# A change to a kernel

A Trainium2 kernel in raw Bass. Each change is traced through the code before it is run; then its result is given, and at the end why.

## The inputs

From the reference program:

~~~python
kernel_name = 'mk_prb_d1_jaxref_r4_42e5b3'
~~~

The reference program's inputs, by name, type and shape:

~~~text
L0_attn_x: float32 [8, 512, 256]
L0_attn_in_proj_w: float32 [512, 256]
L0_attn_in_proj_b: float32 [512]
L0_attn_conv_w: float32 [256, 1, 4]
L0_attn_conv_b: float32 [256]
L0_attn_bc_w: float32 [32, 256]
L0_attn_bc_b: float32 [32]
L0_attn_dt_w: float32 [256, 256]
L0_attn_dt_b: float32 [256]
L0_attn_A_log: float32 [256, 16]
L0_attn_D: float32 [256]
L0_attn_out_w: float32 [256, 256]
L0_attn_out_b: float32 [256]
L0_attn_ln_g: float32 [256]
L0_attn_ln_b: float32 [256]
L0_ffn_rw1: float32 [256, 256]
L0_ffn_rb1: float32 [256]
L0_ffn_rw2: float32 [256, 8]
L0_ffn_rb2: float32 [8]
L0_ffn_we1: float32 [8, 256, 1024]
L0_ffn_be1: float32 [8, 1024]
L0_ffn_we2: float32 [8, 1024, 256]
L0_ffn_be2: float32 [8, 256]
~~~

## The kernel

This version passes the check below. Parts that the changes do not touch are left out, as marked.

~~~python
from contextlib import ExitStack
import concourse.bass as bass
from concourse import mybir
from concourse.alu_op_type import AluOpType as ALU
ACT = mybir.ActivationFunctionType
AX = mybir.AxisListType
F32 = mybir.dt.float32
BF16 = mybir.dt.bfloat16
I32 = mybir.dt.int32
P = 128
B, L, D = 8, 512, 256
KD = D // P
NST, TAPS = 16, 4
E, H, TOPK = 8, 1024, 2
KH = H // P
TOK = B * L
TT = TOK // P
TB = L // P
EPS = 1e-5
MT = TOPK * TOK // P + E - 1
STEPS = 9
assert STEPS * B - 1 == MT
MC = MT + 3
PARTS = 96
BW = H + D
WBUF = 3
RING = 4
DECAYS = 4
# ... lines 29 to 31 left out
C_INB, C_CW, C_CB, C_DTB, C_D, C_AL, C_RB1, C_BCB, NCOL = 0, 4, 12, 14, 16, 18, 50, 52, 53
NBC = 2 * NST
W_IN, W_BC, W_DT, W_OUT, NW = 0, 512, 544, 800, 1056
# ... lines 35 to 37 left out
def build(nc, x, cols, rows, wmix, wroute, brows, we1, we2, consts, constb, out):
    ctx = ExitStack()
    with ctx:
        def sb(name, shape, dt=F32):
            return ctx.enter_context(nc.sbuf_tensor(name, shape, dt))
        def sem(name):
            return ctx.enter_context(nc.semaphore(name))
# ... lines 45 to 56 left out
        col = sb("col", [P, NCOL])
# ... lines 58 to 63 left out
        gid = sb("gid", [P, MC], I32)
# ... lines 65 to 69 left out
        ring = sb("ring", [P, RING, KD, L])
        da = sb("da", [P, DECAYS, KD, L])
        xx = sb("xx", [P, 2, KD, L])
        xnt, xc = xx[:, 0, :, :], xx[:, 1, :, :]
        gd = sb("gd", [P, 2, KD, L])
        gs, dtt = gd[:, 0, :, :], gd[:, 1, :, :]
        xs = sb("xs", [P, KD, L + TAPS - 1])
        sp = sb("sp", [P, KD, L])
        bcs = sp[0:NBC, 1, :]
        y = sb("y", [P, KD, L])
# ... lines 80 to 82 left out
        rep = sb("rep", [P, REPS, 2, L])
# ... lines 84 to 93 left out
        def rsqrt_part(dve, n, res, var, ti, tf, done, c):
            if n > 0:
                dve.wait_ge(done, c + n)
            if n == 0:
                dve.tensor_scalar(var, var, EPS, None, ALU.add).then_inc(done, 1)
            elif n == 1:
                dve.tensor_single_scalar(ti, var.bitcast(I32), 1, ALU.logical_shift_right).then_inc(done, 1)
            elif n == 2:
                dve.tensor_scalar(res.bitcast(I32), ti, -1.0, float(0x5F3759DF), ALU.mult, ALU.add).then_inc(done, 1)
            elif n % 3 == 0:
                dve.tensor_tensor(tf, res, res, ALU.mult).then_inc(done, 1)
            elif n % 3 == 1:
                dve.scalar_tensor_tensor(tf, tf, -0.5, var, ALU.mult, ALU.mult).then_inc(done, 1)
            else:
                dve.scalar_tensor_tensor(res, tf, 1.5, res, ALU.add, ALU.mult).then_inc(done, 1)
# ... lines 109 to 114 left out
        s_w1 = [sem(f"s_w1_{q}") for q in range(WBUF)]
# ... lines 116 to 118 left out
        xnb = [da[:, q, :, :].rearrange("p k (j f) -> p (k j) f", j=2) for q in range(2)]
# ... lines 120 to 130 left out
        xtb = [xnt, xc]
# ... lines 132 to 139 left out
        nslot_big = w1s[:, WBUF - 1, 0, 0:E * MC]
# ... lines 141 to 147 left out
        s_xn_stored = [sem(f"s_xn_stored{q}") for q in range(2)]
# ... lines 149 to 167 left out
        with nc.Block() as block:
            @block.sync
            def _(sync):
# ... lines 171 to 175 left out
                def store(h, q):
                    sync.wait_ge(s_xn, h * 8 + 4 * q + 4)
                    sync.dma_start(xn_v[h * 2 + q], xnb[q]).then_inc(s_xn_stored[q], 16)
# ... lines 179 to 184 left out
            def _(pool):
                for r in range(3):
                    pool.dma_start(spare[32 * r:32 * r + 32, :], brows).then_inc(s_bias_in, 16)
                for i in range(0, B // 2):
                    for q in range(2):
                        n = i * 2 + q
                        xa = xall[:, bass.ts(n, TB), :]
# ... lines 192 to 194 left out
                        pool.tensor_tensor(xa, xa, xnb[q], ALU.add).then_inc(s_residual, 1)
# ... lines 196 to 200 left out
                def link(ins):
                    n[0] += 1
                    ins.then_inc(s_bias_step, 1)
                    pool.wait_ge(s_bias_step, n[0])
                for r in range(3):
                    rows_e = stage1[32 * r:32 * r + E, :]
                    link(pool.tensor_tensor(rows_e, rows_e, rowb[32 * r:32 * r + E, 0:D], ALU.add))
# ... lines 208 to 216 left out
            def _(dve):
# ... lines 218 to 224 left out
                def invert(g):
                    first, last = groups[g]
                    at = slice(first * TB, (last + 1) * TB)
                    dve.wait_ge(s_meanvar, (last + 1) * TB)
                    rsqrt(dve, rstd1[:, at], mv1[:, at, 1], ti1[:, at], tf1[:, at], s_rsqrt, g * RSQ)
                def norm(h, q):
                    if h > 0:
                        dve.wait_ge(s_xn_stored[q], h * 16)
                        dve.wait_ge(s_turned, (h * 2 + q) * 2 - 2)
                        dve.wait_ge(s_residual, h * 2 + q - 1)
                    for j in range(TB):
                        t = (h * 2 + q) * TB + j
                        dve.tensor_scalar(xnb[q][:, j, :], xall[:, t, :], mv1[:, t, 0:1], rstd1[:, t:t + 1],
                                          ALU.subtract, ALU.mult).then_inc(s_xn, 1)
# ... lines 239 to 295 left out
            def _(act):
                act.dma_start(ident[:, :], consts[:, K_ID:K_ID + P]).then_inc(s_const, 16)
                act.dma_start(wr, wroute).then_inc(s_const, 16)
                act.dma_start(col[:, :], cols).then_inc(s_const, 16)
# ... lines 300 to 302 left out
                def copy_xt(h, q):
                    act.wait_ge(s_xt_stored[q], h * 16)
                    for k in range(KD):
                        act.wait_ge(s_turned, h * 4 + 2 * q + k + 1)
                        act.activation(xtb[q][:, k, :], psum[f"up{k}"][:, :], ACT.Copy).then_inc(s_xt_copied, 1)
                def hidden(h, q):
                    for m in range(KD):
                        act.wait_ge(s_route_mm, h * 4 + 2 * q + m + 1)
                        act.activation(rv[q][:, m, :], psum[f"tr{m}"][:, :], ACT.Silu,
                                       bias=col[:, C_RB1 + m:C_RB1 + m + 1]).then_inc(s_route_hidden, 1)
                def copy_logits(h, q):
                    act.wait_ge(s_logits_mm, h * 2 + q + 1)
                    act.activation(logit[:, bass.ts(h * 2 + q, TB), :],
                                   psum["yx"][:, 0:TB * E].rearrange("p (j e) -> p j e", e=E),
                                   ACT.Copy).then_inc(s_logits, 1)
                act.wait_ge(s_const, 48)
                act.activation(scrap[:, 0:1], col[:, 0:1], ACT.Silu).then_inc(s_logits, 1)
                copy_xt(0, 0)
                copy_xt(0, 1)
                hidden(0, 0)
# ... lines 323 to 326 left out
                for i in range(0, B // 2 - 1):
                    copy_xt(i + 1, 0)
                    hidden(i, 1)
                    copy_logits(i, 0)
                    copy_xt(i + 1, 1)
                    hidden(i + 1, 0)
                    copy_logits(i, 1)
                hidden(B // 2 - 1, 1)
# ... lines 335 to 340 left out
        k_iota, k_j = ks[:, K_IOTA - P:K_J - P], ks[:, K_J - P:K_128 - P]
        k_128, k_rst = ks[:, K_128 - P:K_RST - P], ks[:, K_RST - P:K_TOK - P]
        k_tok, k_pad = ks[:, K_TOK - P:K_PAD - P], ks[:, K_PAD - P:NK - P]
        both = th[:, P:2 * P].bitcast(BF16)
        KT = TOPK * TT
        pv = th[:, 256:1024].rearrange("p (n c) -> p n c", c=KT)
        slotf, af, bf, idv, wv, l01, e2 = (pv[:, i, :] for i in range(7))
        sloti, ai, bi = (pv[:, i, :].bitcast(I32) for i in range(7, 10))
        em = pv[:, 10, :]
        cnt, nt, sinc, st = em[:, 0:8], em[:, 8:16], em[:, 16:24], em[:, 24:32]
        st128, unit = em[:, 32:40], em[:, 40:48]
# ... lines 352 to 361 stand in the diff
        s_counts = sem("s_counts")
        s_values = sem("s_values")
        s_pos_onehot = sem("s_pos_onehot")
        s_ids_in = sem("s_ids_in")
# ... lines 366 to 372 stand in the diff
        s_sum = sem("s_sum")
        s_scanned = sem("s_scanned")
        s_a = sem("s_a")
        s_pad = sem("s_pad")
        s_xnt = sem("s_xnt")
        s_xtok = sem("s_xtok")
        s_fr_ready = sem("s_fr_ready")
        s_fr_read = sem("s_fr_read")
        s_tap0 = sem("s_tap0")
        s_taps = sem("s_taps")
# ... lines 383 to 386 left out
        s_conv = sem("s_conv")
# ... lines 388 to 407 left out
        s_hidden = sem("s_hidden")
        s_down_ready = sem("s_down_ready")
        s_weighed = sem("s_weighed")
        s_scattered = sem("s_scattered")
        CT = KD * (TAPS - 1)
        IN = 8
# ... lines 414 to 425 stand in the diff
        front = {use: n for n, use in enumerate(uses)}
        def positive(n):
            return not isinstance(n, int) or n > 0
        with nc.Block() as block:
            @block.sync
            def _(sync):
                def load_xnt(b):
                    sync.wait_ge(s_fr_ready, front["gate", b - 1, 1] + 1)
# ... lines 434 to 446 left out
                def load_w1(b, i):
                    j, q = b * STEPS + i, i % WBUF
                    e = sync.value_load(te_i[0:1, bass.ds(j, 1)], min_val=0, max_val=E - 1)
                    if positive(b) or i >= WBUF:
                        sync.wait_ge(s_up_ready, j * 2 - 2 * WBUF + 2)
                    sync.dma_start(w1s[:, q, :, :],
                                   we1[bass.ds(e, 1)].rearrange("o (k p) h -> p (o k) h", p=P)).then_inc(s_w1[q], 16)
                def store_bc(b):
                    if b == 0:
                        sync.wait_ge(s_first_read, 1)
                    else:
                        sync.wait_ge(s_fr_read, front["bc", b, 0] + 1)
# ... lines 459 to 468 left out
                for i in range(WBUF):
                    load_w1(0, i)
                store_bc(0)
                sync.wait_ge(s_tables, 2)
                for g in range(REPS):
                    load_rep(g)
                sync.dma_start(xtok[:, :, :], xn_v[0]).then_inc(s_xtok, 16)
                for b in range(B):
# ... lines 477 to 488 stand in the diff
                            load_xtok(b)
# ... lines 490 to 496 stand in the diff
                                            bass.IndirectOffsetOnAxis(ap=gid[:, j:j + 1], axis=0)).then_inc(s_gathered[j % 2], 16)
                def scatter(s, b, i):
                    if s > 0:
                        pool.wait_ge(s_scattered, s * 16)
                    if i == 5:
                        pool.wait_ge(s_out_rows, (b + B) * 16)
                    pool.wait_ge(s_weighed, s + 1)
                    pool.indirect_dma_start(out[:, :], bass.IndirectOffsetOnAxis(ap=sid[:, s:s + 1], axis=0), yo[:, :], None,
                                            bounds_check=TOK - 1, oob_is_err=False,
                                            compute_op=ALU.add).then_inc(s_scattered, 16)
                def add_state(b, i, r):
# ... lines 508 to 513 left out
                    pool.tensor_tensor(y[:, :, :], y[:, :, :], ring[:, g % RING, :, :],
                                       ALU.add).then_inc(s_sum, 1)
                def gated(b):
                    pool.wait_ge(s_sum, (b + 1) * NST)
                    pool.wait_ge(s_fr_read, front["gate", b, 1] + 1)
                    pool.tensor_tensor(y[:, :, :], y[:, :, :], gs[:, :, :], ALU.mult).then_inc(s_y_gated, 1)
                def add_eps(b):
                    var = mv[:, :, 1]
                    pool.wait_ge(s_ln_meanvar, (b + 1) * TB)
                    pool.tensor_scalar(var, var, EPS, None, ALU.add).then_inc(s_ln_eps, 1)
                def newton(b):
                    pool.wait_ge(s_ln_seed, b + 1)
                    pool.wait_ge(s_ln_eps, b + 1)
                    pool.tensor_tensor(rt_t[:, :], rstd[:, :], rstd[:, :], ALU.mult).then_inc(s_ln_newton, 1)
                    pool.wait_ge(s_ln_newton, b * 6 + 1)
                    pool.tensor_tensor(rt_t[:, :], rt_t[:, :], mv[:, :, 1], ALU.mult).then_inc(s_ln_newton, 1)
                    pool.wait_ge(s_ln_newton, b * 6 + 2)
                    pool.tensor_scalar(rt_t[:, :], rt_t[:, :], -0.5, 1.5, ALU.mult, ALU.add).then_inc(s_ln_newton, 1)
                    pool.wait_ge(s_ln_newton, b * 6 + 3)
                    pool.tensor_tensor(rstd[:, :], rt_t[:, :], rstd[:, :], ALU.mult).then_inc(s_ln_newton, 1)
                    pool.wait_ge(s_ln_newton, b * 6 + 4)
                    pool.tensor_tensor(rt_t[:, :], mv[:, :, 0], rstd[:, :], ALU.mult).then_inc(s_ln_newton, 1)
                    pool.wait_ge(s_ln_newton, b * 6 + 5)
                    pool.tensor_scalar(rt_t[:, :], rt_t[:, :], -1.0, None, ALU.mult).then_inc(s_ln_newton, 1)
                def finish(b):
                    pool.wait_ge(s_ln_normed, (b + 1) * TB)
                    pool.tensor_tensor(xtok[:, :, :], xtok[:, :, :],
                                       gam[:, :].unsqueeze(1).to_broadcast([P, TB, D]), ALU.mult).then_inc(s_ln_scaled, 1)
                def add_out(b, tiles, scaled):
                    pool.wait_ge(s_scattered, tiles * 16)
                    pool.wait_ge(s_ln_scaled, scaled)
                    pool.dma_start(out_v[b], xtok[:, :, :], accum_op=ALU.add).then_inc(s_out_rows, 16)
                def step(b, i, prev=None, last=False):
                    s = b * STEPS + i
                    if s + 3 < MT:
# ... lines 549 to 551 left out
                    if not (last and i == STEPS - 1):
                        scatter(s, b, i)
                    if i == 2 and prev is not None:
                        add_eps(prev)
                    if i == 3 and prev is not None:
                        newton(prev)
                    if i < IN and not (last and i == IN - 1):
                        add_state(b, i, 1)
                    if i == IN - 1 and not last:
                        gated(b)
# ... lines 562 to 580 stand in the diff
                    for i in range(STEPS):
                        step(b, i, prev=b - 1 if b > 0 else None, last=b == B - 1)
                pool.wait_ge(s_scattered, MT * 16)
                for half in range(2):
                    pool.wait_ge(s_last_scaled[half], 2)
                    pool.dma_start(out_v[B - 1][:, 2 * half:2 * half + 2, :], xtok[:, 2 * half:2 * half + 2, :],
                                   accum_op=ALU.add).then_inc(s_out_rows, 16)
                for q in range(2):
                    pool.wait_ge(s_gathered[q], 16 * ((MT + 1 - q) // 2))
                pool.wait_ge(s_scattered, 16 * MT)
                pool.wait_ge(s_out_rows, 16 * (2 * B + 1))
            @block.scalar
            def _(act):
                act.activation(aneg, aneg, ACT.Exp).then_inc(s_a, 1)
                def conv_in(b, m, f):
# ... lines 596 to 598 left out
                    act.activation(xsv[:, m, :], psum["fr"][:, :], ACT.Identity,
                                   bias=col[:, C_INB + m:C_INB + m + 1]).then_inc(s_fr_read, 1)
# ... lines 601 to 605 left out
                    w = C_CW + TAPS * m
                    act.activation(xc[:, m, :], xs[:, m, 0:L], ACT.Identity, scale=col[:, w:w + 1],
                                   bias=col[:, C_CB + m:C_CB + m + 1]).then_inc(s_tap0, 1)
                def gate_in(b, m, f):
                    if positive(b) and m == 0:
                        act.wait_ge(s_y_gated, b)
                    act.wait_ge(s_fr_ready, f + 1)
                    act.activation(gs[:, m, :], psum["fr"][:, :], ACT.Silu,
                                   bias=col[:, C_INB + KD + m:C_INB + KD + m + 1]).then_inc(s_fr_read, 1)
                def conv_act(b):
                    act.wait_ge(s_taps, (b + 1) * CT)
                    for m in range(KD):
                        act.activation(xc[:, m, :], xc[:, m, :], ACT.Silu).then_inc(s_conv, 1)
                def first_bc():
                    act.wait_ge(s_first_mm, 1)
                    act.wait_ge(s_link, 1)
                    act.wait_ge(s_bias_step, 3)
                    act.activation(bcs, psum[FIRST[0]][0:NBC, :], ACT.Identity,
                                   bias=col[0:NBC, C_BCB:C_BCB + 1]).then_inc(s_first_read, 1)
                def first_dt(m):
# ... lines 626 to 628 left out
                    act.activation(sp[:, m, :], psum[FIRST[m + 1]][:, :], ACT.Abs,
                                   bias=col[:, C_DTB + m:C_DTB + m + 1]).then_inc(s_softplus, 1)
                    act.activation(xsv[:, m, :], psum[FIRST[m + 1]][:, :], ACT.Identity,
                                   bias=col[:, C_DTB + m:C_DTB + m + 1]).then_inc(s_first_read, 1)
                def bc_in(b, f):
                    act.wait_ge(s_fr_ready, f + 1)
                    act.wait_ge(s_dt, b)
                    act.activation(bcs, psum["fr"][0:NBC, :], ACT.Identity,
                                   bias=col[0:NBC, C_BCB:C_BCB + 1]).then_inc(s_fr_read, 1)
                def dt_in(b, m, f):
# ... lines 639 to 641 left out
                    act.activation(sp[:, m, :], psum["fr"][:, :], ACT.Abs,
                                   bias=col[:, C_DTB + m:C_DTB + m + 1]).then_inc(s_softplus, 1)
                    act.activation(xsv[:, m, :], psum["fr"][:, :], ACT.Identity,
                                   bias=col[:, C_DTB + m:C_DTB + m + 1]).then_inc(s_fr_read, 1)
                def exp_dt(b):
                    act.wait_ge(s_softplus, b * 4 + 2)
                    act.activation(sp[:, :, :], sp[:, :, :], ACT.Exp, scale=-1.0).then_inc(s_softplus, 1)
# ... lines 649 to 651 left out
                def start_sum(b):
                    if b > 0:
                        act.wait_ge(s_fr_ready, front["out", b - 1, 1] + 1)
                    else:
                        act.wait_ge(s_tables, 2)
                    act.wait_ge(s_conv, (b + 1) * KD)
                    for m in range(KD):
                        act.activation(y[:, m, :], xc[:, m, :], ACT.Copy, scale=col[:, C_D + m:C_D + m + 1]).then_inc(s_y_start, 1)
                def decay(b, i, r):
# ... lines 661 to 664 left out
                    for k in range(KD):
                        n = i * NU + r
                        act.activation(da[:, g % DECAYS, k, 1:], dtt[:, k, 1:], ACT.Exp,
                                       scale=aneg[:, k, n:n + 1]).then_inc(s_decay, 1)
                def copy_x(j):
                    act.wait_ge(s_x_turned, j + 1)
# ... lines 671 to 686 stand in the diff
                    if n >= 4:
                        act.wait_ge(s_table, n - 3)
                    act.activation(scrap[:, n % 4:n % 4 + 1], col[:, 0:1], func).then_inc(s_table, 1)
                    tables[0] += 1
                def hidden(j, h):
                    act.wait_ge(s_up_ready, j * 2 + h + 1)
                    if h == 0 and j >= HBUF:
                        act.wait_ge(s_down_ready, j - HBUF + 1)
                    act.activation(ht[:, j % HBUF, 4 * h:4 * h + 4, :],
                                   psum[f"up{h}"][:, :].rearrange("p (k c) -> p k c", c=P),
                                   ACT.Silu).then_inc(s_hidden, 1)
                def weigh(j):
# ... lines 699 to 701 left out
                    act.activation(yo[:, :], yx_y, ACT.Copy, scale=wslot[:, bass.ds(j, 1)]).then_inc(s_weighed, 1)
# ... lines 703 to 705 left out
                def seed_exp(b):
                    act.wait_ge(s_ln_log, b + 1)
                    act.activation(rstd[:, :], rt_l[:, :], ACT.Exp, scale=-0.5).then_inc(s_ln_seed, 1)
                def normalise(b):
                    act.wait_ge(s_ln_newton, b * 6 + 6)
                    for j in range(TB):
                        act.activation(xtok[:, j, :], xtok[:, j, :], ACT.Identity, scale=rstd[:, j:j + 1],
                                       bias=rt_t[:, j:j + 1]).then_inc(s_ln_normed, 1)
                def step(b, i):
                    s = b * STEPS + i
                    prepare = b < B - 1
                    if i + 1 < IN and s > 0:
                        decay(b, i + 1, 0)
                    if i == 7 and prepare:
                        ln_dt(b + 1)
                    if s + 1 < MT:
# ... lines 722 to 728 stand in the diff
                    if i in (2, 3) and prepare:
                        conv_in(b + 1, i - 2, front["in", b + 1, i - 2])
                    if i == 4 and prepare:
                        conv_act(b + 1)
                    if i == 5 and prepare:
                        bc_in(b + 1, front["bc", b + 1, 0])
                        dt_in(b + 1, 0, front["dt", b + 1, 0])
                    if i == 6 and prepare:
                        dt_in(b + 1, 1, front["dt", b + 1, 1])
                    if i == 3 and b > 0:
                        seed_root(b - 1)
                    table_of(ACT.Exp)
                    if i == 3 and b > 0:
                        seed_exp(b - 1)
                    if s + 2 < MT:
                        copy_x(s + 2)
                    if i + 1 < IN:
                        decay(b, i + 1, 1)
                    if i == 8 and prepare:
                        for r in range(NU):
                            decay(b + 1, 0, r)
                    if s < MT:
                        weigh(s)
                    if i == 4 and b > 0:
# ... lines 753 to 784 stand in the diff
                act.wait_ge(s_ln_rsqrt, RSQ)
                for j in (0, 1):
                    act.wait_ge(s_last_centred, j + 1)
                    act.activation(xtok[:, j, :], xtok[:, j, :], ACT.Copy, scale=rstd[:, j:j + 1]).then_inc(s_last_scaled[0], 1)
            @block.vector
            def _(dve):
                dve.memset(xs[:, :, 0:TAPS - 1], 0.0).then_inc(s_pad, 1)
                dve.wait_ge(s_a, 1)
                dve.tensor_scalar(aneg, aneg, -1.0, None, ALU.mult).then_inc(s_a, 1)
                dve.wait_ge(s_pad, 1)
                def tap(b, m, t):
                    if t == 1:
                        dve.wait_ge(s_tap0, b * KD + m + 1)
                    else:
                        dve.wait_ge(s_taps, b * CT + (TAPS - 1) * m + t - 1)
                    w = C_CW + TAPS * m + t
                    dve.scalar_tensor_tensor(xc[:, m, :], xs[:, m, t:t + L], col[:, w:w + 1], xc[:, m, :],
                                             ALU.mult, ALU.add).then_inc(s_taps, 1)
                def inputs(b):
# ... lines 804 to 806 left out
                    dve.scalar_tensor_tensor(dtt[:, :, :], xsv, 0.0, sp[:, :, :], ALU.max, ALU.add).then_inc(s_dt, 1)
                    dve.wait_ge(s_dt, b + 1)
                    dve.wait_ge(s_conv, (b + 1) * KD)
                    dve.tensor_tensor(u[:, :, :], xc, dtt[:, :, :], ALU.mult).then_inc(s_dtx, 1)
                def times_b(g):
# ... lines 812 to 816 left out
                    dve.tensor_tensor(drive[:, :, :], u[:, :, :],
                                      rep[:, g % REPS, 0:1, :].to_broadcast([P, KD, L]), ALU.mult).then_inc(s_times_b, 1)
                def scan(g):
# ... lines 820 to 822 left out
                    dve.tensor_tensor_scan(states, da[:, g % DECAYS, :, :].rearrange("p k l -> p (k l)"), states, 0.0,
                                           ALU.mult, ALU.add).then_inc(s_scanned, 1)
                def times_c(g):
# ... lines 826 to 828 left out
                    dve.tensor_tensor(ring[:, g % RING, :, :], drive[:, :, :],
                                      rep[:, g % REPS, 1:2, :].to_broadcast([P, KD, L]), ALU.mult).then_inc(s_times_c, 1)
                def gated(b):
                    dve.wait_ge(s_sum, (b + 1) * NST)
                    dve.wait_ge(s_fr_read, front["gate", b, 1] + 1)
                    dve.tensor_tensor(y[:, :, :], y[:, :, :], gs[:, :, :], ALU.mult).then_inc(s_y_gated, 1)
                def add_xn(b, half):
                    if half == 0:
                        dve.wait_ge(s_xtok, b * 16 + 16)
                    dve.wait_ge(s_fr_ready, front["out", b, half] + 1)
                    two = xtok[:, 2 * half:2 * half + 2, :]
                    dve.tensor_tensor(two, two, psum["fr"][:, :].rearrange("p (j d) -> p j d", j=2), ALU.add).then_inc(s_fr_read, 1)
                def statistics(b, j):
                    if j % 2 == 0:
                        dve.wait_ge(s_fr_read, front["out", b, j // 2] + 1)
# ... lines 844 to 856 left out
                def between(b, i, k):
# ... lines 858 to 866 left out
                    if i in (2, 3) and k >= 5 and b < B - 1:
                        tap(b + 1, i - 2, k - 4)
# ... lines 869 to 879 left out
                def link(ins):
                    steps[0] += 1
                    ins.then_inc(s_link, 1)
# ... lines 883 to 885 left out
                link(dve.tensor_tensor(lg, logit.rearrange("p t e -> p e t"),
                                       rowb[:, D:D + E].unsqueeze(2).to_broadcast([P, E, TT]), ALU.add))
                index = k_iota[:, 0:E].unsqueeze(2).to_broadcast([P, E, TT])
                def largest(of, top, k):
                    best = af[:, k * TT:(k + 1) * TT]
                    link(dve.tensor_reduce(best, of.rearrange("p e t -> p t e"), AX.X, ALU.max))
                    link(dve.tensor_tensor(beats, of, best.unsqueeze(1).to_broadcast([P, E, TT]), ALU.is_equal))
                    link(dve.scalar_tensor_tensor(tmp, index, -float(E), beats, ALU.add, ALU.mult))
                    link(dve.tensor_reduce(bf[:, 0:TT], tmp.rearrange("p e t -> p t e"), AX.X, ALU.min))
                    link(dve.scalar_tensor_tensor(top, index, -float(E),
                                                  bf[:, 0:TT].unsqueeze(1).to_broadcast([P, E, TT]), ALU.add, ALU.is_equal))
                largest(lg, top0, 0)
                link(dve.scalar_tensor_tensor(rank, top0, -3.0e38, lg, ALU.mult, ALU.add))
                largest(rank, top1, 1)
                dve.tensor_tensor(both.rearrange("p (e t) -> p e t", e=E), top0, top1, ALU.add).then_inc(s_both, 1)
                dve.tensor_tensor(l01[:, 0:TT], af[:, TT:2 * TT], af[:, 0:TT], ALU.subtract).then_inc(s_diff, 1)
                dve.wait_ge(s_counts, 2)
                tot = psum["totals"][:, 0:256]
                link(dve.tensor_tensor_scan(incl.rearrange("p e t -> p (e t)"), k_rst, tot, 0.0, ALU.mult, ALU.add))
                link(dve.tensor_tensor(slot, incl, tot.rearrange("p (e t) -> p e t", e=E), ALU.subtract))
                link(dve.tensor_copy(cnt, incl[:, :, TT - 1]))
                link(dve.tensor_tensor(tmp, cnt.unsqueeze(2).to_broadcast([P, E, TT]),
                                       k_128.unsqueeze(1).to_broadcast([P, E, TT]), ALU.is_gt))
                link(dve.tensor_reduce(nt, tmp, AX.X, ALU.add))
                link(dve.memset(unit, 1.0))
                link(dve.tensor_tensor_scan(sinc, unit, nt, 0.0, ALU.mult, ALU.add))
                link(dve.tensor_tensor(st, sinc, nt, ALU.subtract))
                link(dve.tensor_scalar(st128, st, float(P), None, ALU.mult))
                link(dve.tensor_tensor(slot, slot, psum["before"][:, 0:256].rearrange("p (e t) -> p e t", e=E), ALU.add))
                link(dve.tensor_tensor(slot, slot, st128.unsqueeze(2).to_broadcast([P, E, TT]), ALU.add))
                for k, top in enumerate((top0, top1)):
                    link(dve.tensor_tensor(tmp, top, slot, ALU.mult))
                    link(dve.tensor_reduce(slotf[:, k * TT:(k + 1) * TT], tmp.rearrange("p e t -> p t e"), AX.X, ALU.add))
# ... lines 919 to 921 left out
                link(dve.tensor_copy(af, ai))
                link(dve.tensor_copy(bf, bi))
                link(dve.tensor_tensor(idv.rearrange("p (k t) -> p k t", k=TOPK),
                                       k_tok.unsqueeze(1).to_broadcast([P, TOPK, TT]),
                                       bf.rearrange("p (k t) -> p k t", k=TOPK), ALU.subtract))
                dve.wait_ge(s_exp2, 1)
                link(dve.tensor_scalar(l01[:, TT:2 * TT], e2[:, 0:TT], 1.0, None, ALU.add))
                link(dve.reciprocal(wv[:, 0:TT], l01[:, TT:2 * TT]))
                dve.tensor_tensor(wv[:, TT:2 * TT], e2[:, 0:TT], wv[:, 0:TT], ALU.mult).then_inc(s_values, 1)
# ... lines 931 to 966 stand in the diff
                    inputs(b)
                    for i in range(IN):
                        step(b, i)
                for g in (B * NST - 2, B * NST - 1):
                    dve.wait_ge(s_times_c, g + 1)
                    dve.wait_ge(s_sum, g)
                    dve.tensor_tensor(y[:, :, :], y[:, :, :], ring[:, g % RING, :, :], ALU.add).then_inc(s_sum, 1)
                dve.wait_ge(s_sum, B * NST)
                dve.wait_ge(s_fr_read, front["gate", B - 1, 1] + 1)
                for half in range(2):
                    at = slice(half * L // 2, (half + 1) * L // 2)
                    dve.tensor_tensor(y[:, :, at], y[:, :, at], gs[:, :, at], ALU.mult).then_inc(s_y_gated, 1)
                def last_sum(j):
                    dve.wait_ge(s_last_out, j + 1)
                    dve.tensor_tensor(xtok[:, j, :], xtok[:, j, :], psum[LAST[j]][:, 0:D], ALU.add).then_inc(s_last_sum, 1)
# ... lines 982 to 987 left out
                def last_centre(j):
                    dve.wait_ge(s_ln_meanvar, (B - 1) * TB + j + 1)
                    dve.scalar_tensor_tensor(xtok[:, j, :], xtok[:, j, :], mv[:, j, 0:1], gam[:, :],
                                             ALU.subtract, ALU.mult).then_inc(s_last_centred, 1)
# ... lines 992 to 1006 left out
                for j in (2, 3):
                    dve.wait_ge(s_last_centred, j + 1)
                    dve.tensor_scalar(xtok[:, j, :], xtok[:, j, :], rstd[:, j:j + 1], None, ALU.mult).then_inc(s_last_scaled[1], 1)
            @block.tensor
            def _(pe):
                def project(at, rows_out, f, src):
                    if positive(f):
                        pe.wait_ge(s_fr_read, f)
                    for k in range(KD):
                        mm = pe.matmul(psum["fr"][0:rows_out, :], wm[:, k, at:at + rows_out], src[:, k, :],
                                       start=(k == 0), stop=(k == KD - 1))
                    mm.then_inc(s_fr_ready, 1)
                def proj_in(b, m, f):
                    if m == 0:
                        pe.wait_ge(s_xnt, b * 16 + 16)
                    project(W_IN + m * P, P, f, xnt)
                def proj_bc(b, f):
                    pe.wait_ge(s_conv, b * KD + KD)
                    project(W_BC, NBC, f, xc)
                def proj_dt(m, f):
                    project(W_DT + m * P, P, f, xc)
                def proj_out(b, half):
                    pe.wait_ge(s_y_gated, b + 1)
                    pe.wait_ge(s_fr_read, front["out", b, half])
                    for c in range(2):
                        j = 2 * half + c
                        dst = psum["fr"][:, c * D:(c + 1) * D]
                        pe.matmul(dst, sel[:, E:E + 1].to_broadcast([PARTS, P]), bpart[:, H:BW],
# ... lines 1035 to 1039 left out
                def last_out(j):
                    pe.wait_ge(s_y_gated, B + j // 2)
                    if j == 0:
                        pe.wait_ge(s_fr_read, front["out", B - 2, 1] + 3)
                    if j in (1, 2):
                        pe.wait_ge(s_hidden, 2 * MT)
                    if j == 3:
                        pe.wait_ge(s_weighed, MT)
                    dst = psum[LAST[j]][:, 0:D]
                    pe.matmul(dst, sel[:, E:E + 1].to_broadcast([PARTS, P]), bpart[:, H:BW], start=True, stop=False)
# ... lines 1050 to 1060 left out
                def expert(j):
                    return pe.value_load(te_i[0:1, bass.ds(j, 1)], min_val=0, max_val=E - 1)
                def up(b, i, e, h):
                    j, q = b * STEPS + i, i % WBUF
                    if h == 0:
                        pe.wait_ge(s_x_copied, j + 1)
                        pe.wait_ge(s_w1[q], b * (16 * STEPS // WBUF) + 16 * (i // WBUF) + 16)
# ... lines 1068 to 1070 left out
                    pe.matmul(bank[:, :], bup[:, bass.ds(e, 1), :],
                              sel[:, 4 * h:4 * h + 4].unsqueeze(2).to_broadcast([PARTS, 4, P]),
                              start=True, stop=False)
                    for c in range(4):
                        at = (4 * h + c) * P
                        for k in range(KD):
                            mm = pe.matmul(bank[:, c * P:(c + 1) * P], w1s[:, q, k, at:at + P], xgt[:, k, :],
                                           start=False, stop=(c == 3 and k == KD - 1))
                    mm.then_inc(s_up_ready, 1)
                def down(j, e, half):
                    if half == 0:
# ... lines 1082 to 1085 left out
                        pe.matmul(yx_y, sel[:, bass.ds(e, 1)].to_broadcast([PARTS, P]), bpart[:, H:BW],
                                  start=True, stop=False)
                    pe.wait_ge(s_hidden, j * 2 + half + 1)
                    for k in range(half * KH // 2, (half + 1) * KH // 2):
                        mm = pe.matmul(yx_y, ht[:, j % HBUF, k, :], w2[:, bass.ds(e, 1), k, :], start=False, stop=(k == KH - 1))
                    if half == 1:
                        mm.then_inc(s_down_ready, 1)
                def step(b, i, e, e_next):
                    s = b * STEPS + i
                    prepare = b < B - 1
                    if s + 1 < MT:
# ... lines 1097 to 1099 left out
                    if i in (2, 3) and prepare:
                        proj_in(b + 1, i - 2, front["in", b + 1, i - 2])
                    if i == 5 and prepare:
                        proj_bc(b + 1, front["bc", b + 1, 0])
                    if i == 6 and prepare:
                        proj_dt(1, front["dt", b + 1, 1])
# ... lines 1106 to 1112 stand in the diff
                    if s < MT:
                        down(s, e, 0)
# ... lines 1115 to 1121 stand in the diff
                    return e_next, e_after
                pe.wait_ge(s_wmix, 16)
                proj_in(0, 0, 0)
                pe.wait_ge(s_both, 1)
# ... lines 1126 to 1138 stand in the diff
                def first(bank, at, rows_out):
                    for k in range(KD):
                        mm = pe.matmul(psum[bank][0:rows_out, :], wm[:, k, at:at + rows_out], xc[:, k, :],
# ... lines 1142 to 1153 stand in the diff
                e = expert(0)
                pe.wait_ge(s_bias_parts, 2)
                for h in range(2):
                    up(0, 0, e, h)
                turn_x(1)
                e_next = expert(1)
                for b in range(B):
                    for i in range(STEPS):
                        e, e_next = step(b, i, e, e_next)
# ... lines 1163 to 1166 left out
def kernel(**inputs):
# ... lines 1168 to 1176 left out
    pairs = np.arange(NBC).reshape(2, NST).T.reshape(-1)
    bcb = np.concatenate([a["attn_bc_b"][pairs], np.zeros(P - NBC, np.float32)])
# ... lines 1179 to 1183 left out
    lay = {
        "x": a["attn_x"].reshape(TOK, D),
        "cols": np.concatenate([by_part(a["attn_in_proj_b"]), a["attn_conv_w"].reshape(KD, P, TAPS).transpose(1, 0, 2).reshape(P, -1),
# ... lines 1187 to 1199 left out
    lay["consts"] = np.concatenate([
        np.eye(P, dtype=np.float32), one * p, one * np.arange(MC, dtype=np.float32),
        one * (P * np.arange(TT, dtype=np.float32)), one * reset,
        p[:, None] + P * np.arange(TT, dtype=np.float32) - TOK, p[:, None] + TOK], axis=1)
# ... lines 1204 to 1211 left out
    res = nc.dram_tensor("out_0", (TOK, D), F32, kind="ExternalOutput").ap()
    build(nc, *args, res)
    r = run_bass_kernel_spmd(nc, [arrays], core_ids=[0])
    return r.results[0]["out_0"].reshape(B, L, D)
~~~

## The check

Each version is built for the chip and then run in the instruction-level simulator with its race detector on. The run must end, and the outputs must be finite and agree with the reference within bounds. A version can fail by a data race, a semaphore race, a deadlock, NaN or inf, wrong values, a read of memory that it has not written, or a refusal by the build. The simulator fills memory that was never written with NaN and refuses most reads of bytes that still belong to an earlier tile. The race detector takes semaphore waits and drains, with what follows from them, as order. Queue order serves between TensorE's matmuls and transposes, except in the row-tile case below; on another engine it does not order a compute instruction's write after an earlier compute instruction's read, whatever the distance. It also counts as data races, when nothing orders them, two engines on one PSUM bank and 32-partition quadrant, reads included; two matmuls from different row tiles of one tiling mode into one bank and quadrant; and two Pool instructions in which different Q7 cores both read or both write the same 16 partitions, the cores being counted from each operand's start partition. A wait on an engine's compute instruction covers its earlier compute instructions. Most reads of SBUF or PSUM bytes last written under another tensor's name are refused, padding included.

## Change 1, to the kernel above

~~~diff
--- before.py
+++ after.py
@@ -352,10 +352,12 @@
         CH = 8
         NCH = KT // CH
         ob = [ring[:, q, :, :].rearrange("p k (a c) -> p (k a) c", c=P) for q in range(2)]
-        pair = [a.rearrange("p b k l -> p (b k l)") for a in (da[:, 0:2, :, :], gd[:, :, :, :])]
-        oa = [a[:, 2 * CH * MC:3 * CH * MC].rearrange("p (a c) -> p a c", c=MC) for a in pair]
-        ov = [a[:, 0:2 * CH * MC].rearrange("p (a v c) -> p a v c", v=2, c=MC) for a in pair]
+        placed = da.rearrange("p b k l -> p (b k l)")
+        ov = [placed[:, q * 2 * CH * MC:(q + 1) * 2 * CH * MC].rearrange("p (a v c) -> p a v c", v=2, c=MC)
+              for q in range(2)]
+        products = [a[:, k, :] for a in (ring[:, 2, :, :], ring[:, 3, :, :], da[:, 3, :, :]) for k in range(KD)]
         s_link = sem("s_link")
+        s_products = sem("s_products")
         s_diff = sem("s_diff")
         s_exp2 = sem("s_exp2")
         s_both = sem("s_both")
@@ -366,7 +368,6 @@
         s_expert = sem("s_expert")
         s_first_mm = sem("s_first_mm")
         s_first_read = sem("s_first_read")
-        s_tile_onehot = sem("s_tile_onehot")
         s_weights_in = sem("s_weights_in")
         s_placed = sem("s_placed")
         s_tables = sem("s_tables")
@@ -414,12 +415,12 @@
         NU = NST // IN
         xsv = xs[:, :, TAPS - 1:]
         yx_y, tr_x = psum["yx"][:, 0:D], psum["up0"][:, 0:D]
-        uses = [("in", 0, 0), ("in", 0, 1)]
+        uses = [("in", 0, 0), ("in", 0, 1), ("gate", 0, 0), ("gate", 0, 1)]
         FIRST = ("up1", "yx", "tr0")
         for b in range(B):
             if b > 0:
                 uses.append(("out", b - 1, 1))
-            uses += [("gate", b, 0), ("gate", b, 1)]
+                uses += [("gate", b, 0), ("gate", b, 1)]
             if b < B - 1:
                 uses += [("in", b + 1, 0), ("in", b + 1, 1), ("bc", b + 1, 0), ("dt", b + 1, 0), ("dt", b + 1, 1)]
             uses.append(("out", b, 0))
@@ -477,12 +478,12 @@
                     for i in range(STEPS):
                         if i == 1 and b < B - 1:
                             load_xnt(b + 1)
+                        if b * STEPS + i + WBUF < MT:
+                            load_w1(b + (i + WBUF) // STEPS, (i + WBUF) % STEPS)
                         for r in range(NU if i < IN else 0):
                             g = b * NST + i * NU + r + REPS
                             if g < B * NST:
                                 load_rep(g)
-                        if b * STEPS + i + WBUF < MT:
-                            load_w1(b + (i + WBUF) // STEPS, (i + WBUF) % STEPS)
                         if i == 5 and b < B - 1:
                             store_bc(b + 1)
                         if i == 7 and b > 0:
@@ -490,7 +491,7 @@
             @block.gpsimd
             def _(pool):
                 def gather(j):
-                    pool.wait_ge(s_tables, 2)
+                    pool.wait_ge(s_tables, 1)
                     if j > 1:
                         pool.wait_ge(s_x_turned, j - 1)
                     pool.indirect_dma_start(xg[:, j % 2, :], None, xn_d[:, :],
@@ -562,19 +563,31 @@
                     if i == 4 and prev is not None:
                         finish(prev)
                         add_out(prev, s + 1, prev + 1)
-                def ids_in(n):
+                def first_taps(m):
+                    pool.wait_ge(s_tap0, m + 1)
+                    for t in range(1, TAPS):
+                        if t > 1:
+                            pool.wait_ge(s_taps, (TAPS - 1) * m + t - 1)
+                        at = (TAPS - 1) * m + t
+                        pool.wait_ge(s_products, at)
+                        pool.tensor_tensor(xc[:, m, :], xc[:, m, :], products[at - 1], ALU.add).then_inc(s_taps, 1)
+                def weights_in(n):
                     q = n % 2
-                    pool.wait_ge(s_values, 1)
                     if n > 1:
                         pool.wait_ge(s_placed, n - 1)
-                    pool.wait_ge(s_tile_onehot, n + 1)
-                    pool.tensor_tensor(ov[q][:, :, 0, :], oa[q],
-                                       idv[:, bass.ts(n, CH)].unsqueeze(2).to_broadcast([P, CH, MC]),
-                                       ALU.mult).then_inc(s_ids_in, 1)
+                    for c in range(CH):
+                        at = n * CH + c
+                        ins = pool.tensor_scalar(ov[q][:, c, 1, :], k_j, af[:, at:at + 1], wv[:, at:at + 1],
+                                                 ALU.is_equal, ALU.mult)
+                    ins.then_inc(s_weights_in, 1)
+                for m in range(KD):
+                    first_taps(m)
+                for q in range(2):
+                    pool.wait_ge(s_xn_stored[q], 16 * B // 2)
+                pool.wait_ge(s_values, 1)
                 for n in range(NCH):
-                    ids_in(n)
+                    weights_in(n)
                 pool.wait_ge(s_out_rows, 16 * B)
-                pool.wait_ge(s_tables, 2)
                 for j in range(3):
                     gather(j)
                 for b in range(B):
@@ -671,16 +684,6 @@
                     if positive(j):
                         act.wait_ge(s_up_ready, j * 2)
                     act.activation(xgt[:, :, :], tr_x.rearrange("p (k c) -> p k c", k=KD), ACT.Copy).then_inc(s_x_copied, 1)
-                def weights_in(n):
-                    q = n % 2
-                    act.wait_ge(s_values, 1)
-                    if n > 1:
-                        act.wait_ge(s_placed, n - 1)
-                    act.wait_ge(s_tile_onehot, n + 1)
-                    for c in range(CH):
-                        at = n * CH + c
-                        act.activation(ov[q][:, c, 1, :], oa[q][:, c, :], ACT.Copy,
-                                       scale=wv[:, at:at + 1]).then_inc(s_weights_in, 1)
                 tables = [0]
                 def table_of(func):
                     n = tables[0]
@@ -722,7 +725,7 @@
                         table_of(ACT.Silu)
                         for h in range(2):
                             hidden(s + 1, h)
-                    if i in (0, 1):
+                    if i in (0, 1) and b > 0:
                         gate_in(b, i, front["gate", b, i])
                     if i == 0 and b > 0:
                         start_sum(b)
@@ -753,32 +756,36 @@
                         normalise(b - 1)
                     if i == 6 and prepare:
                         exp_dt(b + 1)
+                def products_of(m):
+                    for t in range(1, TAPS):
+                        w = C_CW + TAPS * m + t
+                        act.activation(products[(TAPS - 1) * m + t - 1], xs[:, m, t:t + L], ACT.Copy,
+                                       scale=col[:, w:w + 1]).then_inc(s_products, 1)
                 conv_in(0, 0, 0)
+                products_of(0)
                 conv_in(0, 1, 1)
+                products_of(1)
                 act.wait_ge(s_diff, 1)
                 act.activation(e2[:, 0:TT], l01[:, 0:TT], ACT.Exp).then_inc(s_exp2, 1)
-                for n in range(NCH):
-                    if n == 4:
-                        conv_act(0)
-                    if n == 5:
-                        first_bc()
-                    weights_in(n)
+                for m in range(KD):
+                    gate_in(0, m, front["gate", 0, m])
+                conv_act(0)
+                first_bc()
                 for m in range(KD):
                     first_dt(m)
                 exp_dt(0)
+                copy_x(0)
                 ln_dt(0)
+                table_of(ACT.Silu)
+                for h in range(2):
+                    hidden(0, h)
+                copy_x(1)
                 table_of(ACT.Exp)
                 act.wait_ge(s_a, 2)
                 for r in range(NU):
                     decay(0, 0, r)
-                copy_x(0)
                 decay(0, 1, 0)
-                table_of(ACT.Silu)
-                for h in range(2):
-                    hidden(0, h)
-                copy_x(1)
                 start_sum(0)
-                table_of(ACT.Exp)
                 for b in range(B):
                     for i in range(STEPS):
                         step(b, i)
@@ -931,36 +938,32 @@
                 def one_hot(n):
                     q = n % 2
                     if n > 1:
-                        dve.wait_ge(s_ids_in, n - 1)
-                        dve.wait_ge(s_weights_in, (n - 1) * CH)
-                    dve.tensor_tensor(oa[q], k_j.unsqueeze(1).to_broadcast([P, CH, MC]),
-                                      af[:, bass.ts(n, CH)].unsqueeze(2).to_broadcast([P, CH, MC]),
-                                      ALU.is_equal).then_inc(s_tile_onehot, 1)
-                    if n > 1:
                         dve.wait_ge(s_placed, n - 1)
+                    for c in range(CH):
+                        at = n * CH + c
+                        ins = dve.tensor_scalar(ov[q][:, c, 0, :], k_j, af[:, at:at + 1], idv[:, at:at + 1],
+                                                ALU.is_equal, ALU.mult)
+                    ins.then_inc(s_ids_in, 1)
                     dve.tensor_tensor(ob[q], k_iota.unsqueeze(1).to_broadcast([P, CH, P]),
                                       bf[:, bass.ts(n, CH)].unsqueeze(2).to_broadcast([P, CH, P]),
                                       ALU.is_equal).then_inc(s_pos_onehot, 1)
                 for q in range(2):
                     dve.wait_ge(s_xn_stored[q], 16 * B // 2)
-                for m in range(KD):
-                    for n in (2 * m, 2 * m + 1):
-                        one_hot(n)
-                    for t in range(1, TAPS):
-                        tap(0, m, t)
+                for n in range(3):
+                    one_hot(n)
                 big = nslot_big.rearrange("p (c e) -> p c e", e=E)
                 link(dve.tensor_tensor(big, st.unsqueeze(1).to_broadcast([P, MC, E]),
                                        k_j.unsqueeze(2).to_broadcast([P, MC, E]), ALU.is_le))
                 link(dve.tensor_reduce(wslot[:, :], big, AX.X, ALU.add))
                 dve.tensor_scalar(te_i[:, :], wslot[:, :], -1.0, None, ALU.add).then_inc(s_expert, 1)
-                for n in range(4, NCH):
+                for n in range(3, NCH):
                     one_hot(n)
                 dve.wait_ge(s_placed, NCH)
                 ids = psum["up0"][:, 0:MC]
                 dve.wait_ge(s_expert, 1)
+                dve.tensor_scalar(gid[:, :], ids, k_pad, float(TOK - 1), ALU.add, ALU.min).then_inc(s_tables, 1)
                 link(dve.tensor_scalar(sid[:, :], ids, k_pad, None, ALU.add))
                 dve.tensor_copy(wslot[:, :], psum["up0"][:, MC:2 * MC]).then_inc(s_tables, 1)
-                dve.tensor_scalar(gid[:, :], ids, k_pad, float(TOK - 1), ALU.add, ALU.min).then_inc(s_tables, 1)
                 for r in range(DECAYS):
                     dve.memset(da[:, r, :, 0], 0.0).then_inc(s_scanned, 1)
                 for b in range(B):
@@ -1106,7 +1109,7 @@
                     if s + 1 < MT:
                         up(b, i + 1, e_next, 1)
                     e_after = expert(s + 2) if s + 2 < MT else None
-                    if i == 0:
+                    if i == 0 and b > 0:
                         proj_in(b, KD, front["gate", b, 0])
                     if i == 5 and prepare:
                         proj_dt(0, front["dt", b + 1, 0])
@@ -1115,7 +1118,7 @@
                         if s + 2 < MT:
                             turn_x(s + 2)
                         down(s, e, 1)
-                    if i == 0:
+                    if i == 0 and b > 0:
                         proj_in(b, KD + 1, front["gate", b, 1])
                     if i == 8 and prepare:
                         proj_out(b, 0)
@@ -1126,13 +1129,15 @@
                 pe.matmul(psum["before"][:, 0:256], tri, both, start=True, stop=True).then_inc(s_counts, 1)
                 pe.matmul(psum["totals"][:, 0:256], ones, both, start=True, stop=True).then_inc(s_counts, 1)
                 proj_in(0, 1, 1)
+                for m in range(KD):
+                    proj_in(0, KD + m, front["gate", 0, m])
                 def place(q, a, first, last):
                     return pe.matmul(psum["up0"][:, 0:2 * MC], ob[q][:, a, :],
                                      ov[q][:, a, :, :].rearrange("p v c -> p (v c)"), start=first, stop=last)
                 def chunk(n):
                     pe.wait_ge(s_pos_onehot, n + 1)
                     pe.wait_ge(s_ids_in, n + 1)
-                    pe.wait_ge(s_weights_in, (n + 1) * CH)
+                    pe.wait_ge(s_weights_in, n + 1)
                     for a in range(CH):
                         mm = place(n % 2, a, n == 0 and a == 0, n == NCH - 1 and a == CH - 1)
                     mm.then_inc(s_placed, 1)
@@ -1142,12 +1147,11 @@
                                        start=(k == 0), stop=(k == KD - 1))
                     mm.then_inc(s_first_mm, 1)
                 for n in range(NCH):
-                    if n == 4:
-                        pe.wait_ge(s_conv, KD)
-                        first(FIRST[0], W_BC, NBC)
-                        for m in range(KD):
-                            first(FIRST[m + 1], W_DT + m * P, P)
                     chunk(n)
+                pe.wait_ge(s_conv, KD)
+                first(FIRST[0], W_BC, NBC)
+                for m in range(KD):
+                    first(FIRST[m + 1], W_DT + m * P, P)
                 pe.wait_ge(s_first_read, 3)
                 turn_x(0)
                 pe.wait_ge(s_tables, 2)
~~~

### Trace

1. The diff, hunk by hunk.
 - Views: `oa` goes; `ov` becomes two slices of flat `da`; `products` names six rows in `ring[:,2]`, `ring[:,3]` and `da[:,3]`.
 - Semaphores: `s_products` added, `s_tile_onehot` removed.
 - `uses`: gate(0,0) and gate(0,1) move into the initial list, still at front indices 2 and 3.
 - Sync: `load_w1` goes ahead of the `load_rep` calls in a step.
 - Pool: `gather` waits `s_tables` 1 instead of 2, and the separate `wait_ge(s_tables, 2)` is deleted; Pool gains `first_taps` and `weights_in`.
 - ACT: loses `weights_in`, gains `products_of`, and has its prologue reordered.
 - DVE: `one_hot` writes ids directly; taps of batch 0 leave; the `gid` write moves ahead of the `sid` and `wslot` writes.
 - PE: gates of batch 0 go early, the `s_weights_in` unit changes, and the `first` matmuls follow all chunks.

2. Space of the new views. MT = 64+7 = 71 and MC = 74. One `ov` slice is 2*8*74 = 1184 words, so q=0 covers 0..1183 and q=1 covers 1184..2367 of 4096. `da[:,3]` starts at 3072, so the products there are clear of `ov`. `ob` uses `ring[:,0]` and `ring[:,1]`; the products use slots 2 and 3. The old `xnb` bytes are words 0..2047, so each writer needs both stores done: DVE waits `s_xn_stored[q]` at 64 for both q, and Pool now does so too. The aliases of the DVE routing scratch (`lg`, `tmp`, `incl`) are left out, so nothing is concluded about them.

3. Do the products and taps count correctly? m=0 gives indices 0,1,2 and m=1 gives 3,4,5. `first_taps` waits `s_products` at 1..3, then 4..6, and reads `products[at - 1]`. It waits `s_tap0` m+1 before t=1, and `s_taps` 3m+t-1 before t=2 and 3. Six increments reach CT=6, which `conv_act(0)` waits for. DVE's batch 1 tap starts from `s_tap0` 3, issued by ACT after that wait, so the two engines' increments on `s_taps` are ordered. The pad read of `xs` is the same kind that tap 0 makes; its wait lies in left-out lines.

4. Can `first_dt` overwrite `xs` while a product reads it? ACT queue order would not cover that write after a read. The matmuls of `first` wait `s_conv` 2, after `s_taps` 6, after `s_products` 6. `first_bc` makes ACT wait `s_first_mm` 1 before `first_dt`, so the reads have finished.

5. `weights_in` and `one_hot`. Chunk n waits `s_pos_onehot`, `s_ids_in` and `s_weights_in`, each at n+1; each is raised once per chunk, on the last of its instructions. KT=64 and CH=8 give NCH=8. For n=2 both writers wait `s_placed` 1, so chunk 0 has been consumed; n=7 waits 6. The v=0 and v=1 rows are separate bytes. The Pool operands are SBUF, with two pointer scalars out of the same fp32 `pv` view, so they share a dtype.

6. Is there a cycle in the new order? PE: `proj_in(0,1,1)` waits `s_fr_read` 1, gate 0 waits 2 (both from `conv_in`), and gate 1 waits 3 from `gate_in(0,0)`. That ACT instruction follows the `s_diff` wait, which DVE meets without `s_counts`. Chunks then need only DVE and Pool, and `first` needs `conv_act`. No ring of waits appears. Front numbers: in(1,0)=4 waits `s_fr_read` 4, which is two conv reads and two gate reads.

7. Does `load_w1` ahead of `load_rep` harm anything? It waits `s_up_ready` at j*2-4; for j=3 that is 2, met by `up(0,0,...)` in the PE prologue. Nothing closes a loop there.

8. The `s_tables` change. DVE now issues:
 `gid` from `ids`, inc to 1;
 `link(dve.tensor_scalar(sid[:, :], ids, ...))`;
 `dve.tensor_copy(wslot[:, :], psum["up0"][:, MC:2 * MC]).then_inc(s_tables, 1)`, inc to 2.
 All three read bank up0. A gather needs only `gid`, so value 1 is right for its index operand. The question is what the old value 2 also protected.

9. Bank up0 on PE. `tr_x = psum["up0"][:, 0:D]` is the target of the turned activations, which `copy_x` reads. After chunk 7 PE runs:
 `pe.wait_ge(s_first_read, 3)`
 `turn_x(0)`
 `pe.wait_ge(s_tables, 2)`.
 So the wait for 2 stands behind the write. Formerly `turn_x(0)` needed gathered rows in `xg`, the gather needed `s_tables` 2, and 2 was the increment of the last DVE read of up0. That chain ordered the PE write after every DVE read.

10. The new chain. `turn_x(0)` depends on gather 0, which depends on `s_tables` 1, which covers only the `gid` read. The later reads for `sid` (columns 0..73) and `wslot` (74..147) are not covered. `tr_x` spans columns 0..255 of that bank, so the bytes overlap as well as the bank and quadrants.

11. Could another wait cover them? `s_first_read` 3 comes from ACT after `first_bc` and `first_dt`; the printed ACT lines there wait `s_first_mm`, `s_link` 1 and `s_bias_step` 3. The printed `s_link` value is an early one, and `first_dt`'s waits are left out. `s_out_rows` 16*B on Pool concerns DRAM stores. ACT meets `s_tables` 2 only in `start_sum(0)`, after `copy_x(0)`. Sync's wait at 2 guards `load_rep`, which does not feed `turn_x(0)`. The body of `turn_x` is left out; no printed line gives it a wait on `s_tables`, and the explicit wait after the call suggests it has none.

12. The time gap does not rescue this. A gather takes microseconds and two small DVE reads will probably end sooner, but between these two engines the detector takes only semaphore waits and drains, with what follows from them, as order. The Trainium skill's PSUM page also says that a TensorE write and a VectorE read on one bank and quadrant must be guarded by a semaphore.

13. Later users of the tables: ACT waits `s_tables` 2 in `start_sum(0)` before `weigh(0)`, and `scatter` waits `s_weighed`, so `wslot` and `sid` themselves are ordered for their readers. Only bank reuse loses its order.

14. Weighing: the tap, product, one-hot and gate moves close by their waits. The weakened gather wait drops the sole printed order between DVE's `sid`/`wslot` reads of up0 and PE's `turn_x(0)` write there. The order is missing on every schedule, so the forecast is a data race, before any value comparison.

Verdict before the run: it fails with a data race (chance of passing: 10 in 100).

### Result

The version failed with a data race.

~~~text
PsumBankConflict: PSUM bank conflict (core 0): PE WRITE(ps_up0) and the earlier DVE READ(ps_up0) both use PSUM bank 0, partitions 0-31, and nothing orders them: the earlier instruction is DVE instruction #274 and engine PE is only synchronized with DVE instructions through #272.
Prior Instruction I-5629 : DVE TensorCopy wait:S[s_link]>=38 out=[dt.float32@wslot_set:[[74, 128], [1, 74]]] in=[dt.float32@ps_up0_set+74:[[512, 128], [1, 74]]]  update:S[s_tables]++1
Current Instruction I-7233 :  PE Matmult wait:S[s_gathered0]>=16 out=[dt.float32@ps_up0_set:[[512, 128], [1, 128]]] in=[dt.float32@ident_set:[[128, 128], [1, 128]], dt.float32@xg_set:[[512, 128], [1, 128]]] start_tensor_calc=True stop_tensor_calc=True is_transpose=True tile_size=(128, 128) tile_position=(0, 0) 
~~~

## Trying a fix

Step 10 found it. DVE #274, the `wslot` copy, reads `ps_up0+74`; PE's first transpose of `turn_x(0)`, waiting only `s_gathered0` 16, is synchronized through #272, the `gid` write. PE needs `s_tables` 2 before that transpose; the gather may keep 1.

~~~diff
--- before.py
+++ after.py
@@ -1154,6 +1154,6 @@
                     first(FIRST[m + 1], W_DT + m * P, P)
                 pe.wait_ge(s_first_read, 3)
+                pe.wait_ge(s_tables, 2)
                 turn_x(0)
-                pe.wait_ge(s_tables, 2)
                 e = expert(0)
                 pe.wait_ge(s_bias_parts, 2)
~~~

Value 2 comes from the `wslot` copy, which follows the `gid` and `sid` reads, so PE writes up0 after all three. DVE reaches it from `s_placed` 8, raised by PE's chunks, so no ring of waits forms, and no count changes. `wslot` and `sid` readers keep their own waits. The risk is a second fault in the batch loop, where left-out waits meet the moved gates and loads; passing is the likelier outcome. Chance of passing: 80 in 100.

The patched version passed the check.

The pass confirms that the wait for `s_tables` 2 ahead of `turn_x(0)` closes the reported conflict, and no second fault showed in the batch loop; the patched version was not run on a chip. The patch cures the fault. It gives up only the possible overlap of `turn_x(0)` with the `sid` and `wslot` reads, and the early gather stays. No run tested the moved hunks one by one.

## Why change 1 failed

The rule comes from the check and from the PSUM page of the Trainium skill: two engines on one PSUM bank and quadrant need a semaphore order.

In the passing kernel gather 0 waited for `s_tables` 2, raised by the last of DVE's three reads of up0, so the gathered data carried that order to PE. In change 1 gather 0 waits for 1, raised by the `gid` read alone, and the chain no longer covers the other two reads.

The PSUM page makes such an overlap a real hardware error with wrong data. On a chip (not run) the gather's roughly 2 µs probably outlasts two small reads, so actual harm is unclear.

The trace in hindsight. The forecast was right. Steps 8 to 11 decided it, and they hold. Steps 9 and 11 rested on the left-out body of `turn_x`; the message settles that doubt, since it shows PE synchronized with DVE only through #272 at the transpose, so no wait on `s_tables` 2 came before it. The pass of the patched version bears out the closings of steps 2 to 7 in the simulator: it keeps the moved taps, products, one-hots, gates and loads, and has no second fault that the check reports.

To carry over. When a wait on a shared counter is lowered so that a gather starts sooner, list every access the old value covered, and check that each later instruction that reuses that memory, here the PE write to the PSUM bank, is still ordered after them, by a wait of its own or through a chain of waits.
